# Self-attention projection weights loaded and split by column quarters, with the later quarters and the output weight moved into the first sequence's steps

A Trainium2 kernel in raw Bass, reviewed for correctness before it was run.

## The reference

~~~python
import numpy as np
import jax
import jax.numpy as jnp
def _softmax(x, axis=-1):
    return jax.nn.softmax(x, axis=axis)
def _gelu(x):
    return jax.nn.gelu(x, approximate=True)
def _silu(x):
    return jax.nn.silu(x)
def _sigmoid(x):
    return jax.nn.sigmoid(x)
def _layernorm(x, axis=-1, eps=1e-05):
    m = jnp.mean(x, axis=axis, keepdims=True)
    v = jnp.var(x, axis=axis, keepdims=True)
    return (x - m) / jnp.sqrt(v + eps)
def _scatter_add(tgt, idx, src, axis=0):
    return tgt.at[idx].add(src)
def _segment_sum(src, seg, n):
    return jax.ops.segment_sum(src, seg, n)
kernel_name = 'mk_xattn_seq_d1_seqx_r4_661fa9'
def setup_inputs(seed: int=0):
    np.random.seed(seed)
    _w = jnp.asarray
    def _rec_inputs():
        import jax
        import jax.numpy as jnp
        _rk = jax.random.key(seed)
        x = -0.0002928 + 1 * jax.random.normal(jax.random.fold_in(_rk, 1), (32, 256, 256), jnp.float32)
        _lenS = 256 - jax.random.randint(jax.random.fold_in(_rk, 7), (32,), 0, max(1, 256 // 4) + 1, jnp.int32)
        _lenS2 = 256 - jax.random.randint(jax.random.fold_in(_rk, 8), (32,), 0, max(1, 256 // 4) + 1, jnp.int32)
        _ctx_768P = jax.random.normal(jax.random.fold_in(_rk, 11), (32, 16, 192), jnp.float32)
        _ctx_768c = jax.random.dirichlet(jax.random.fold_in(_rk, 511), 0.3 * jnp.ones((16,), jnp.float32), (32, 256))
        _ctx_768t = jnp.einsum('bsk,bkd->bsd', _ctx_768c, _ctx_768P)
        _ctx_768t = _ctx_768t * jax.lax.rsqrt(jnp.mean(jnp.square(_ctx_768t)) + 1e-12) * 0.953939
        ctx_768 = -0.00423632 + 0.9977 * (_ctx_768t + 0.3 * jax.random.normal(jax.random.fold_in(_rk, 611), (32, 256, 192), jnp.float32))
        return (x, ctx_768)
    x, ctx_768 = _rec_inputs()
    def _L0_xattn_setup():
        import jax, jax.numpy as jnp
        import numpy as np
        DIM, HEADS, DHEAD, CTX_DIM = (256, 16, 64, 192)
        INNER = HEADS * DHEAD
        FF_HID = 4 * DIM
        EPS = 1e-05
        def _ln(x, g, b):
            mu = jnp.mean(x, axis=-1, keepdims=True)
            var = jnp.mean(jnp.square(x - mu), axis=-1, keepdims=True)
            return (x - mu) * jax.lax.rsqrt(var + EPS) * g + b
        def _attn(x, ctx, Wq, Wk, Wv, Wo, bo):
            b, n, _ = x.shape
            m = ctx.shape[1]
            q = (x @ Wq).reshape(b, n, HEADS, DHEAD)
            k = (ctx @ Wk).reshape(b, m, HEADS, DHEAD)
            v = (ctx @ Wv).reshape(b, m, HEADS, DHEAD)
            scale = DHEAD ** (-0.5)
            sim = jnp.einsum('bihd,bjhd->bhij', q, k) * scale
            attn = jax.nn.softmax(sim, axis=-1)
            out = jnp.einsum('bhij,bjhd->bihd', attn, v).reshape(b, n, INNER)
            return out @ Wo + bo
        key = jax.random.key(seed)
        ks = jax.random.split(key, 24)
        def w(k, shape, fan_in):
            return jax.random.normal(k, shape, jnp.float32) * fan_in ** (-0.5)
        inp = {'x': jax.random.normal(ks[0], (2, 512, DIM), jnp.float32), 'context': jax.random.normal(ks[1], (2, 77, CTX_DIM), jnp.float32), 'Wq1': w(ks[2], (DIM, INNER), DIM), 'Wk1': w(ks[3], (DIM, INNER), DIM), 'Wv1': w(ks[4], (DIM, INNER), DIM), 'Wo1': w(ks[5], (INNER, DIM), INNER), 'bo1': jnp.zeros((DIM,), jnp.float32), 'Wq2': w(ks[6], (DIM, INNER), DIM), 'Wk2': w(ks[7], (CTX_DIM, INNER), CTX_DIM), 'Wv2': w(ks[8], (CTX_DIM, INNER), CTX_DIM), 'Wo2': w(ks[9], (INNER, DIM), INNER), 'bo2': jnp.zeros((DIM,), jnp.float32), 'Wp': w(ks[10], (DIM, 2 * FF_HID), DIM), 'bp': jnp.zeros((2 * FF_HID,), jnp.float32), 'W2': w(ks[11], (FF_HID, DIM), FF_HID), 'b2': jnp.zeros((DIM,), jnp.float32), 'g1': jnp.ones((DIM,), jnp.float32), 'be1': jnp.zeros((DIM,), jnp.float32), 'g2': jnp.ones((DIM,), jnp.float32), 'be2': jnp.zeros((DIM,), jnp.float32), 'g3': jnp.ones((DIM,), jnp.float32), 'be3': jnp.zeros((DIM,), jnp.float32)}
        return inp
    _L0_xattn_all = _L0_xattn_setup()
    _L0_xattn_in = {k: v for k, v in _L0_xattn_all.items() if k in ('Wq1', 'Wk1', 'Wv1', 'Wo1', 'bo1', 'Wq2', 'Wk2', 'Wv2', 'Wo2', 'bo2', 'Wp', 'bp', 'W2', 'b2', 'g1', 'be1', 'g2', 'be2', 'g3', 'be3')}
    del _L0_xattn_all
    return {'x': x, 'ctx_768': ctx_768, 'L0_xattn_Wq1': _L0_xattn_in['Wq1'], 'L0_xattn_Wk1': _L0_xattn_in['Wk1'], 'L0_xattn_Wv1': _L0_xattn_in['Wv1'], 'L0_xattn_Wo1': _L0_xattn_in['Wo1'], 'L0_xattn_bo1': _L0_xattn_in['bo1'], 'L0_xattn_Wq2': _L0_xattn_in['Wq2'], 'L0_xattn_Wk2': _L0_xattn_in['Wk2'], 'L0_xattn_Wv2': _L0_xattn_in['Wv2'], 'L0_xattn_Wo2': _L0_xattn_in['Wo2'], 'L0_xattn_bo2': _L0_xattn_in['bo2'], 'L0_xattn_Wp': _L0_xattn_in['Wp'], 'L0_xattn_bp': _L0_xattn_in['bp'], 'L0_xattn_W2': _L0_xattn_in['W2'], 'L0_xattn_b2': _L0_xattn_in['b2'], 'L0_xattn_g1': _L0_xattn_in['g1'], 'L0_xattn_be1': _L0_xattn_in['be1'], 'L0_xattn_g2': _L0_xattn_in['g2'], 'L0_xattn_be2': _L0_xattn_in['be2'], 'L0_xattn_g3': _L0_xattn_in['g3'], 'L0_xattn_be3': _L0_xattn_in['be3']}
def reference(x, ctx_768, L0_xattn_Wq1, L0_xattn_Wk1, L0_xattn_Wv1, L0_xattn_Wo1, L0_xattn_bo1, L0_xattn_Wq2, L0_xattn_Wk2, L0_xattn_Wv2, L0_xattn_Wo2, L0_xattn_bo2, L0_xattn_Wp, L0_xattn_bp, L0_xattn_W2, L0_xattn_b2, L0_xattn_g1, L0_xattn_be1, L0_xattn_g2, L0_xattn_be2, L0_xattn_g3, L0_xattn_be3):
    import jax
    import jax.numpy as jnp
    def _L0_xattn_ref(x, context, Wq1, Wk1, Wv1, Wo1, bo1, Wq2, Wk2, Wv2, Wo2, bo2, Wp, bp, W2, b2, g1, be1, g2, be2, g3, be3):
        import jax, jax.numpy as jnp
        import numpy as np
        DIM, HEADS, DHEAD, CTX_DIM = (256, 16, 64, 192)
        INNER = HEADS * DHEAD
        FF_HID = 4 * DIM
        EPS = 1e-05
        def _ln(x, g, b):
            mu = jnp.mean(x, axis=-1, keepdims=True)
            var = jnp.mean(jnp.square(x - mu), axis=-1, keepdims=True)
            return (x - mu) * jax.lax.rsqrt(var + EPS) * g + b
        def _attn(x, ctx, Wq, Wk, Wv, Wo, bo):
            b, n, _ = x.shape
            m = ctx.shape[1]
            q = (x @ Wq).reshape(b, n, HEADS, DHEAD)
            k = (ctx @ Wk).reshape(b, m, HEADS, DHEAD)
            v = (ctx @ Wv).reshape(b, m, HEADS, DHEAD)
            scale = DHEAD ** (-0.5)
            sim = jnp.einsum('bihd,bjhd->bhij', q, k) * scale
            attn = jax.nn.softmax(sim, axis=-1)
            out = jnp.einsum('bhij,bjhd->bihd', attn, v).reshape(b, n, INNER)
            return out @ Wo + bo
        h = _ln(x, g1, be1)
        x = _attn(h, h, Wq1, Wk1, Wv1, Wo1, bo1) + x
        h = _ln(x, g2, be2)
        x = _attn(h, context, Wq2, Wk2, Wv2, Wo2, bo2) + x
        h = _ln(x, g3, be3)
        y = h @ Wp + bp
        a, gate = (y[..., :FF_HID], y[..., FF_HID:])
        x = a * jax.nn.gelu(gate, approximate=False) @ W2 + b2 + x
        return x
    x = _L0_xattn_ref(x, ctx_768, L0_xattn_Wq1, L0_xattn_Wk1, L0_xattn_Wv1, L0_xattn_Wo1, L0_xattn_bo1, L0_xattn_Wq2, L0_xattn_Wk2, L0_xattn_Wv2, L0_xattn_Wo2, L0_xattn_bo2, L0_xattn_Wp, L0_xattn_bp, L0_xattn_W2, L0_xattn_b2, L0_xattn_g1, L0_xattn_be1, L0_xattn_g2, L0_xattn_be2, L0_xattn_g3, L0_xattn_be3)
    return x
_drawn_inputs = setup_inputs
def setup_inputs(seed=0):
    import zlib
    import numpy as np
    out = dict(_drawn_inputs(seed))
    spreads = {'L0_xattn_bo1': (0.0, 0.1),
     'L0_xattn_bo2': (0.0, 0.1),
     'L0_xattn_bp': (0.0, 0.1),
     'L0_xattn_b2': (0.0, 0.1),
     'L0_xattn_g1': (1.0, 0.2),
     'L0_xattn_be1': (0.0, 0.1),
     'L0_xattn_g2': (1.0, 0.2),
     'L0_xattn_be2': (0.0, 0.368),
     'L0_xattn_g3': (1.0, 0.2),
     'L0_xattn_be3': (0.0, 0.1)}
    factors = {}
    for name, (base, spread) in spreads.items():
        noise = np.random.default_rng([zlib.crc32(name.encode()), seed]).standard_normal(out[name].shape)
        drawn = base * np.exp(spread * noise) if base else spread * noise
        out[name] = jnp.asarray(drawn.astype(out[name].dtype))
    for name, factor in factors.items():
        out[name] = (out[name] * factor).astype(out[name].dtype)
    return out
~~~

## The kernel before

This version passed the check below.

Parts that the change does not touch are left out, as marked.

~~~python
from contextlib import ExitStack
import concourse.bass as bass
from concourse import mybir
F32 = mybir.dt.float32
F32R = mybir.dt.float32r
ALU = mybir.AluOpType
ACT = mybir.ActivationFunctionType
AX_X = mybir.AxisListType.X
P = 128
DIM = 256
KT = DIM // P
SEQ = 256
TT = SEQ // P
HEADS = 16
DHEAD = 64
INNER = HEADS * DHEAD
PAIRS = HEADS // 2
CTX = 192
FF = 4 * DIM
EPS = 1e-5
SCALE = DHEAD ** -0.5
HEAD_ROWS = (slice(0, DHEAD), slice(DHEAD, P))
RING = 4
SCORES, EXPS, NORMED, TURNED, LOADED, WEIGHTED, PROJECTED = 1, 2, 3, 4, 6, 6, 8
QUAD = 32
QUADS = P // QUAD
TURN = 2 * TT * TT * QUAD
TURN_CONTEXT, TURN_H = 2, 4
V_COLS = INNER // 4
FIRST, LOOP, LAST, DRAIN, SEAM = range(5)
SELF, CROSS = range(2)
def counts(c):
    return not isinstance(c, int) or c > 0
def sequences(nc, eng, n, step):
    def sequence(b, part, stage):
        for p in range(0, PAIRS, 2):
# ... lines 37 to 63 left out
WEIGHTS = ("wq", "wk", "wv", "wo")
W_COLS = KT * INNER
class AttentionWeights:
    def __init__(self, buffer, loaded, hi_ready, lo_ready, sources):
        self.w_hi, self.w_lo, self.w_raw = buffer
        self.loaded, self.hi_ready, self.lo_ready = loaded, hi_ready, lo_ready
        self.sources = dict(zip(WEIGHTS, sources))
    def columns(self, w):
        i = WEIGHTS.index(w)
        return slice(i * W_COLS, (i + 1) * W_COLS)
    def hi(self, w):
        return self.w_hi[:, self.columns(w)]
    def lo(self, w):
        return self.w_lo[:, self.columns(w)]
    def raw(self, w):
        return self.w_raw[:, self.columns(w)]
    def count(self, w):
        return 48 if self.sources[w].shape[0] == CTX else 16
    def load(self, sp):
        for w, src in self.sources.items():
            dst = self.raw(w)
            if src.shape[0] == CTX:
                sp.dma_start(dst[:, 0:INNER], src[0:P, :]).then_inc(self.loaded[w], 16)
                sp.dma_start(dst[0:CTX - P, INNER:], src[P:CTX, :]).then_inc(self.loaded[w], 16)
                sp.dma_start(dst[CTX - P:P, INNER:], src[P:CTX, :]).then_inc(self.loaded[w], 16)
            else:
                sp.dma_start(dst.rearrange("p (k n) -> p k n", n=src.shape[1]),
                             src.rearrange("(k p) n -> p k n", p=P)).then_inc(self.loaded[w], 16)
    def split_high(self, act, w):
        act.wait_ge(self.loaded[w], self.count(w))
        act.activation(self.hi(w), self.raw(w), ACT.Copy,
                       scale=SCALE if w == "wq" else 1.0).then_inc(self.hi_ready[w], 1)
    def split_low(self, eng, w):
        eng.wait_ge(self.hi_ready[w], 1)
        if w == "wq":
            eng.scalar_tensor_tensor(self.lo(w), self.raw(w), SCALE, self.hi(w).bitcast(F32),
                                     ALU.mult, ALU.subtract).then_inc(self.lo_ready[w], 1)
        else:
            eng.tensor_tensor(self.lo(w), self.raw(w), self.hi(w).bitcast(F32),
                              ALU.subtract).then_inc(self.lo_ready[w], 1)
WP_PARTS = 4
class FeedForwardWeights:
    def __init__(self, buffer, loaded, hi_ready, lo_ready, wp, w2):
        self.loaded, self.hi_ready, self.lo_ready, self.wp, self.w2 = loaded, hi_ready, lo_ready, wp, w2
        self.hi, self.lo, self.raw = (b[:, 0:3 * W_COLS] for b in buffer)
        self.hi_free, _, self.raw_free = (b[:, 3 * W_COLS:4 * W_COLS] for b in buffer)
        self.wp_hi, self.wp_lo, self.raw_wp = (b[:, 0:2 * W_COLS] for b in buffer)
        self.w2_hi, self.w2_lo, self.raw_w2 = (b[:, 2 * W_COLS:3 * W_COLS] for b in buffer)
    def load(self, sp, i):
        if i < KT:
            sp.dma_start(self.raw_wp.rearrange("p (k n) -> p k n", k=KT)[:, i],
                         self.wp[i * P:(i + 1) * P, :]).then_inc(self.loaded["wp"], 16)
        else:
            sp.dma_start(self.raw_w2.rearrange("p (k n) -> p k n", n=DIM),
                         self.w2.rearrange("(k p) n -> p k n", p=P)).then_inc(self.loaded["w2"], 16)
    def part(self, i):
        n = 2 * W_COLS // WP_PARTS
        return slice(i * n, (i + 1) * n) if i < WP_PARTS else slice(2 * W_COLS, 3 * W_COLS)
    def split_high(self, act, i):
        if i < WP_PARTS:
            act.wait_ge(self.loaded["wp"], 16 * KT)
        else:
            act.wait_ge(self.loaded["w2"], 16)
        c = self.part(i)
        act.activation(self.hi[:, c], self.raw[:, c], ACT.Copy).then_inc(self.hi_ready, 1)
    def split_low(self, eng, i):
        eng.wait_ge(self.hi_ready, i + 1)
        c = self.part(i)
        eng.tensor_tensor(self.lo[:, c], self.raw[:, c], self.hi[:, c].bitcast(F32),
                          ALU.subtract).then_inc(self.lo_ready, 1)
GROUP = 2
GT = GROUP * TT
GTOK = GROUP * SEQ
HT = FF // P
DOWN = 2
FF_TURN = GT * KT * QUAD
class FeedForward:
    def __init__(self, nc, es, weights, x_in, bp, b2, gamma, beta):
        def sem(name):
            return es.enter_context(nc.semaphore("ff_" + name))
        def kept(name, shape, dt):
            return es.enter_context(nc.sbuf_tensor("ff_" + name, shape, dt))
# ... lines 146 to 157 left out
        with ExitStack() as overlay:
            def sb(name, shape, dt):
                return overlay.enter_context(nc.sbuf_tensor("ff_" + name, shape, dt))
# ... lines 161 to 175 left out
        self.turns = nc.dram_tensor("ff_turns", [QUADS, QUAD, QUADS, FF_TURN], F32).ap()
# ... lines 177 to 199 left out
    def norm_stats(self, nc, dve, b, parity):
        dve.wait_ge(self.x_loaded[parity], 8 * (b - parity) + 16)
        for t in range(GT):
            nc.vector.bn_stats(self.stats[:, t], self.xt[:, parity, t]).then_inc(self.stats_ready, 1)
        dve.wait_ge(self.stats_ready, GT * (b + 1))
        nc.vector.memset(self.pause[:], 0.0)
        for t in range(GT):
            nc.vector.bn_aggr(self.meanvar[:, t], self.stats[:, t]).then_inc(self.meanvar_ready, 1)
        dve.wait_ge(self.meanvar_ready, GT * (b + 1))
        nc.vector.tensor_scalar(self.var_eps[:], self.meanvar[:, :, 1], EPS, None, ALU.add).then_inc(self.var_ready, 1)
    def norm_power(self, pool, b):
        pool.wait_ge(self.var_ready, b + 1)
# ... lines 212 to 236 left out
    def scale_first(self, act, banks):
# ... lines 238 to 243 left out
        act.wait_ge(self.h_t_ready, 1)
        act.activation(self.h_hi[:, 0], self.h_t[:], ACT.Copy).then_inc(self.h_hi_ready, 1)
    def low_first(self, nc, dve):
        dve.wait_ge(self.h_hi_ready, 1)
        nc.vector.tensor_tensor(self.h_lo[:, 0], self.h_t[:], self.h_hi[:, 0].bitcast(F32),
                                ALU.subtract).then_inc(self.h_ready, 1)
def attention(nc, tag, x_in, ctx_in, x_out, weights, bo, gamma, beta, ff, y_stored):
    n = x_in[SELF].shape[0]
    with ExitStack() as es:
        def sb(name, shape, dt):
            return es.enter_context(nc.sbuf_tensor(tag + name, shape, dt))
        def bank(name, banks=1):
            return es.enter_context(nc.psum_tensor(tag + name, [P, banks * 512], F32))
        def sem(name):
            return es.enter_context(nc.semaphore(tag + name))
# ... lines 259 to 277 left out
        eps = sb("eps", [P, TT], F32)
        xres = sb("xres", [P, TT, DIM], F32)
        stats = sb("stats", [P, TT, 6], F32)
        meanvar = sb("meanvar", [P, TT, 2], F32)
        var_eps = sb("var_eps", [P, TT], F32)
        rstd = sb("rstd", [P, TT], F32)
        yout = sb("yout", [P, TT, DIM], F32)
        qk_hi = sb("qk_hi", [P, 2, 2 * SEQ], F32R)
        qk_lo = sb("qk_lo", [P, 2, 2 * SEQ], F32R)
# ... lines 287 to 290 left out
        turns = nc.dram_tensor(tag + "turns", [PAIRS, QUADS, QUAD, QUADS, TURN], F32).ap()
        neg_max = sb("neg_max", [P, 2, 2 * TT], F32)
        row_sum = sb("row_sum", [P, RING, 2 * TT], F32)
        row_inv = sb("row_inv", [P, RING, 2 * TT], F32)
        o_hi = sb("o_hi", [P, 2, SEQ], F32R)
        o_lo = sb("o_lo", [P, 2, SEQ], F32R)
        ps_qk = bank("ps_qk")
        ps_s = bank("ps_s", 4)
        ps_o = bank("ps_o")
        ps_y = bank("ps_y")
        ps_misc = bank("ps_misc")
        scores = ps_s[:].rearrange("p (s h t k) -> p s h t k", s=2, h=2, t=TT)
        scales_loaded = sem("scales_loaded")
        biases_loaded = sem("biases_loaded")
        ident_made = sem("ident_made")
        half_made = sem("half_made")
        x_loaded = sem("x_loaded")
        residual_loaded = sem("residual_loaded")
        ctx_loaded = sem("ctx_loaded")
        xres_ready = sem("xres_ready")
        stats_ready = sem("stats_ready")
        meanvar_ready = sem("meanvar_ready")
        var_ready = sem("var_ready")
        rstd_ready = sem("rstd_ready")
        centred = sem("centred")
# ... lines 316 to 349 left out
        def _(sp):
            def load_context(local):
                c = rows(ctx_in[local])
                sp.dma_start(ct[:, :, 0:CTX], c).then_inc(ctx_loaded, 16)
                sp.dma_start(ct[:, :, CTX:DIM], c[:, :, P:CTX]).then_inc(ctx_loaded, 16)
            def load_next(b, stage):
                local = b - n * stage
# ... lines 357 to 380 left out
            def step(b, p, part, stage):
# ... lines 382 to 386 left out
                for pair in (p, p + 1):
                    if alive(part, pair, TURNED):
                        store_turn(b, pair)
                if part == FIRST and p == 2:
                    weights[CROSS].load(sp)
                if part == SEAM and p >= 2:
                    sp.wait_ge(v_done, PAIRS // 2 * n)
                    sp.wait_ge(qk_done, PAIRS * n)
                    ff_w.load(sp, p // 2 - 1)
                if part in (LOOP, LAST, SEAM) and p == 6:
                    store(b - 1, stage_behind(part, stage))
                if part == SEAM and p == 0:
                    ff.load_consts(nc, sp)
                if part == DRAIN and p == 0:
                    ff.load_first(sp)
                if part != FIRST and p == 2:
                    if counts(c := 16 * (b - 1)):
                        sp.wait_ge(y_stored, c)
                    load_residual(b - 1, stage_behind(part, stage))
            sp.dma_start(xt[:], rows(x_in[SELF][0])).then_inc(x_loaded, 16)
            weights[SELF].load(sp)
            sequences(nc, sp, n, step)
            store(2 * n - 1, CROSS)
        @block.gpsimd
        def _(pool):
            make_identity(nc, pool, ident, ident_made)
            pool.memset(minus_half[:], -0.5).then_inc(half_made, 1)
            pool.memset(eps[:], EPS).then_inc(half_made, 1)
            pool.memset(ff.minus_half[:], -0.5).then_inc(half_made, 1)
            pool.wait_ge(half_made, 3)
            def norm_power(b):
                pool.wait_ge(meanvar_ready, TT * (b + 1))
                if counts(c := b):
# ... lines 420 to 423 left out
            def norm_apply(b):
                pool.wait_ge(rstd_ready, b + 1)
                if counts(c := b):
                    pool.wait_ge(h_transposed, c)
                mean = meanvar[:, :, 0:1].to_broadcast([P, TT, DIM])
                pool.tensor_tensor(xnorm[:], xt[:], mean, ALU.subtract).then_inc(centred, 1)
                pool.wait_ge(centred, b + 1)
                pool.tensor_tensor(xnorm[:], xnorm[:], rstd[:].unsqueeze(2).to_broadcast([P, TT, DIM]),
                                   ALU.mult).then_inc(xnorm_ready, 1)
            def low_h(b):
                pool.wait_ge(h_hi_ready, b + 1)
                pool.tensor_tensor(h_lo[:], h_t[:], h_hi[:].bitcast(F32), ALU.subtract).then_inc(h_ready, 1)
            def low_context(local):
                pool.wait_ge(c_hi_ready, local + 1)
                pool.tensor_tensor(c_lo[:], c_t[:, 0], c_hi[:, 0].bitcast(F32), ALU.subtract).then_inc(c_lo_ready, 1)
            def residual(b, stage):
                pool.wait_ge(residual_loaded, 16 * (b + 1))
                bias = bo_row[:, stage].unsqueeze(1).to_broadcast([P, TT, DIM])
                pool.tensor_tensor(xres[:], xres[:], bias, ALU.add).then_inc(xres_ready, 1)
            def normalise(b, p):
                s = PAIRS * b + p - NORMED
                slot = (p - NORMED) % RING
                pool.wait_ge(inv_ready, s + 1)
                scale = row_inv[:, slot].unsqueeze(2).to_broadcast([P, 2 * TT, SEQ])
                tile = probs[:, slot % 2].rearrange("p h t k -> p (h t) k")
                pool.tensor_tensor(tile, tile, scale, ALU.mult).then_inc(probs_ready, 1)
            def step(b, p, part, stage):
                for pair in (p, p + 1):
                    if alive(part, pair, NORMED):
                        normalise(b, pair)
                if part != FIRST and p == 4:
                    residual(b - 1, stage_behind(part, stage))
                if ahead(part, stage) and p == 2:
                    norm_power(b + 1)
                    norm_apply(b + 1)
                if second(b, stage) and p == 4:
                    weights[CROSS].split_low(pool, "wk")
                if part == LAST and stage == SELF and p == 4:
                    weights[CROSS].split_low(pool, "wo")
                if ahead(part, stage) and p == 6:
                    low_h(b + 1)
                    if stage_ahead(part, stage) == CROSS:
                        low_context(b + 1 - n)
                if part == DRAIN and p == 2:
                    ff.norm_power(pool, 0)
                if part == DRAIN and p in (2, 4):
                    for i in (p - 1, p):
                        ff_w.split_low(pool, i)
            norm_power(0)
            norm_apply(0)
            low_h(0)
            pool.wait_ge(h_ready, 1)
            weights[SELF].split_low(pool, "wo")
            pool.wait_ge(biases_loaded, 32)
            sequences(nc, pool, n, step)
        @block.scalar
        def _(act):
            with nc.allow_non_contiguous_dma(reason="columns of 128 scales"):
                for stage in (SELF, CROSS):
                    act.dma_start(gamma_c[:, stage], gamma[stage].rearrange("(k p) -> p k", p=P)
                                  ).then_inc(scales_loaded, 16)
                    act.dma_start(beta_c[:, stage], beta[stage].rearrange("(k p) -> p k", p=P)
                                  ).then_inc(scales_loaded, 16)
            for stage in (SELF, CROSS):
                act.dma_start(bo_row[:, stage], bo[stage].partition_broadcast(P)).then_inc(biases_loaded, 16)
            def exps(s, slot, h):
                act.wait_ge(neg_max_ready, 2 * s + h + 1)
                if counts(c := s - 1):
                    act.wait_ge(turned, c)
                for t in range(TT):
                    i = TT * h + t
                    last = act.activation(probs[:, slot % 2, h, t], scores[:, slot % 2, h, t], ACT.Exp,
                                          bias=neg_max[:, slot % 2, i:i + 1],
                                          accum_out=row_sum[:, slot, i:i + 1])
                last.then_inc(exps_done, 1)
            def scale_shift(b, stage):
# ... lines 500 to 502 left out
                for k in range(KT):
                    last = act.activation(h_t[:, k], ps_misc[:, k * SEQ:(k + 1) * SEQ], ACT.Identity,
                                          bias=beta_c[:, stage, k:k + 1],
                                          scale=gamma_c[:, stage, k:k + 1])
                last.then_inc(h_t_ready, 1)
            def high_h(b):
# ... lines 509 to 511 left out
                if counts(c := PAIRS // 2 * b):
                    act.wait_ge(v_done, c)
                act.activation(h_hi[:], h_t[:], ACT.Copy).then_inc(h_hi_ready, 1)
            def high_context(b):
                act.wait_ge(c_t_ready, b - n + 1)
                if counts(c := PAIRS * b):
                    act.wait_ge(qk_done, c)
                if counts(c := PAIRS // 2 * b):
                    act.wait_ge(v_done, c)
                act.activation(c_hi[:], c_t[:], ACT.Copy).then_inc(c_hi_ready, 1)
            def copy_v(b, p):
                quarter = p // 2
                act.wait_ge(v_done, PAIRS // 2 * b + quarter + 1)
                if counts(c := PAIRS * (b - 1) + p + 2):
                    act.wait_ge(pv_done, c)
                act.activation(v[:, :, quarter * V_COLS:(quarter + 1) * V_COLS],
                               ps_misc[:].rearrange("p (t n) -> p t n", n=V_COLS), ACT.Copy).then_inc(v_ready, 1)
            def high_o(b, p):
                act.wait_ge(pv_done, PAIRS * b + p - PROJECTED + 2)
                act.activation(o_hi[:].rearrange("p s q -> p (s q)"), ps_o[:], ACT.Copy).then_inc(o_hi_ready, 1)
            def high_parts(g, p):
                act.wait_ge(qk_done, g + 1)
                if counts(c := g - 1):
                    act.wait_ge(scores_done, c)
                act.activation(qk_hi[:, p % 2], ps_qk[:], ACT.Copy).then_inc(qk_hi_ready, 1)
            def step(b, p, part, stage):
                g = PAIRS * b + p
# ... lines 539 to 545 left out
                        exps(g - EXPS, (p - EXPS) % RING, h)
                if part != DRAIN:
                    if ahead(part, stage) and p == TURN_H:
                        scale_shift(b + 1, stage_ahead(part, stage))
                    if ahead(part, stage) and p == 6:
                        high_h(b + 1)
                        if stage_ahead(part, stage) == CROSS:
                            high_context(b + 1)
                    high_parts(g + 1, p + 1)
                if alive(part, p + 1, EXPS):
                    for h in range(2):
                        exps(g + 1 - EXPS, (p + 1 - EXPS) % RING, h)
                if second(b, stage) and p in (0, 2):
                    weights[CROSS].split_high(act, WEIGHTS[p // 2])
                if part == LAST and stage == SELF and p in (0, 2):
                    weights[CROSS].split_high(act, WEIGHTS[2 + p // 2])
                if part == DRAIN and p < 6:
                    for i in ((0,), (1, 2), (3, 4))[p // 2]:
                        ff_w.split_high(act, i)
                if part == DRAIN and p == 4:
                    ff.scale_first(act, (ps_qk, ps_misc))
            weights[SELF].split_high(act, "wq")
            weights[SELF].split_high(act, "wk")
            act.wait_ge(scales_loaded, 64)
            scale_shift(0, SELF)
            high_h(0)
            weights[SELF].split_high(act, "wv")
            weights[SELF].split_high(act, "wo")
            sequences(nc, act, n, step)
        @block.vector
        def _(dve):
            def norm_stats(b):
                dve.wait_ge(x_loaded, 16 * (b + 1))
                for t in range(TT):
                    nc.vector.bn_stats(stats[:, t], xt[:, t]).then_inc(stats_ready, 1)
                dve.wait_ge(stats_ready, TT * (b + 1))
                nc.vector.memset(pause[:], 0.0)
                for t in range(TT):
                    nc.vector.bn_aggr(meanvar[:, t], stats[:, t]).then_inc(meanvar_ready, 1)
            def context_copy(local):
                dve.wait_ge(c_transposed, local + 1)
                nc.vector.tensor_copy(c_t[:].rearrange("p k q -> p (k q)"), ps_misc[:]).then_inc(c_t_ready, 1)
            def output(b):
                dve.wait_ge(wo_done, PAIRS * (b + 1))
                dve.wait_ge(xres_ready, b + 1)
                nc.vector.tensor_tensor(yout[:].rearrange("p t d -> p (t d)"), ps_y[:],
                                        xres[:].rearrange("p t d -> p (t d)"), ALU.add).then_inc(y_added, 1)
            def low_context(local):
                dve.wait_ge(c_hi_ready, local + 1)
                nc.vector.tensor_tensor(c_hi[64:P, 1], c_t[64:P, 1], c_hi[64:P, 1].bitcast(F32),
                                        ALU.subtract).then_inc(c_packed_ready, 1)
            def maxima(s, slot, h):
                r = slice(TT * h, TT * h + TT)
# ... lines 599 to 601 left out
            def low_parts(g, p):
# ... lines 603 to 606 left out
                nc.vector.tensor_tensor(qk_lo[:, slot], ps_qk[:], qk_hi[:, slot].bitcast(F32),
                                        ALU.subtract).then_inc(qk_ready, 1)
            def turn(b, p):
                s = PAIRS * b + p - TURNED
# ... lines 611 to 617 left out
            def inverse(b, p):
                s = PAIRS * b + p - NORMED
                slot = (p - NORMED) % RING
                dve.wait_ge(exps_done, 2 * s + 2)
                nc.vector.reciprocal(row_inv[:, slot], row_sum[:, slot]).then_inc(inv_ready, 1)
            def low_o(b, p):
                dve.wait_ge(o_hi_ready, PAIRS // 2 * b + (p - PROJECTED) // 2 + 1)
                nc.vector.tensor_tensor(o_lo[:].rearrange("p s q -> p (s q)"), ps_o[:],
                                        o_hi[:].rearrange("p s q -> p (s q)").bitcast(F32),
                                        ALU.subtract).then_inc(o_ready, 1)
            def step(b, p, part, stage):
                g = PAIRS * b + p
# ... lines 630 to 635 left out
                if part != DRAIN:
                    low_parts(g, p)
                if part != FIRST and p == 6:
                    output(b - 1)
                if alive(part, p + 1, TURNED):
# ... lines 641 to 646 left out
                    maxima(g - SCORES, (p - SCORES) % 2, 0)
                if part != DRAIN:
                    low_parts(g + 1, p + 1)
                if ahead(part, stage) and p == TURN_CONTEXT and stage_ahead(part, stage) == CROSS:
                    context_copy(b + 1 - n)
                if alive(part, p, SCORES):
                    maxima(g - SCORES, (p - SCORES) % 2, 1)
                if ahead(part, stage) and p == 6 and stage_ahead(part, stage) == CROSS:
                    low_context(b + 1 - n)
                if alive(part, p + 1, SCORES):
                    for h in range(2):
                        maxima(g + 1 - SCORES, (p + 1 - SCORES) % 2, h)
                if second(b, stage) and p == 4:
                    weights[CROSS].split_low(nc.vector, "wq")
                if part == LAST and stage == SELF and p == 4:
                    weights[CROSS].split_low(nc.vector, "wv")
                if part == DRAIN and p == 0:
                    ff_w.split_low(nc.vector, 0)
                    ff.norm_stats(nc, dve, 0, 0)
                if part == DRAIN and p == 2:
                    ff.norm_apply(nc, dve, 0, 0)
                if part == DRAIN and p == 4:
                    ff.low_first(nc, dve)
            norm_stats(0)
            for w in ("wq", "wk", "wv"):
                weights[SELF].split_low(nc.vector, w)
            sequences(nc, dve, n, step)
        @block.tensor
        def _(pe):
            def terms(stage, source_h, w):
                hi, lo = by_k[stage][w]
                if source_h:
                    for k in range(KT):
                        yield h_hi[:, k], hi[:, k]
                        yield h_hi[:, k], lo[:, k]
                    for k in range(KT):
                        yield h_lo[:, k], hi[:, k]
                else:
                    yield c_hi[:, 0], hi[:, 0]
                    yield c_hi[:, 0], lo[:, 0]
                    yield c_hi[:, 1], hi[:, 1]
                    yield c_hi[:, 1], lo[:, 1]
                    yield c_lo[:], hi[:, 0]
            def project_pair(out, p, stage, source_h, w, h_count=None, c_count=None):
                passes = list(terms(stage, source_h, w))
                for i, (a, m) in enumerate(passes):
                    if h_count is not None and i == 2 * KT:
                        pe.wait_ge(h_ready, h_count)
                    if c_count is not None and i == len(passes) - 1:
                        pe.wait_ge(c_lo_ready, c_count)
                    last = nc.tensor.matmul(out, m[:, p * P:(p + 1) * P], a, start=i == 0, stop=i == len(passes) - 1)
                return last
            def project_v(b, p, part, stage):
                quarter = p // 2
                if counts(c := PAIRS // 2 * b + quarter):
                    pe.wait_ge(v_ready, c)
                if ahead(part, stage) and p == TURN_CONTEXT + 2 and stage_ahead(part, stage) == CROSS:
                    pe.wait_ge(c_t_ready, b + 2 - n)
                if ahead(part, stage) and p == TURN_H + 2:
                    pe.wait_ge(h_t_ready, b + 2)
                if part in (FIRST, SEAM) and p == 0:
                    pe.wait_ge(weights[stage].lo_ready["wv"], 1)
                passes = list(terms(stage, stage == SELF, "wv"))
                for t in range(TT):
                    for j, (a, m) in enumerate(passes):
                        last = nc.tensor.matmul(ps_misc[:, t * V_COLS:(t + 1) * V_COLS], a[:, t * P:(t + 1) * P],
                                                m[:, quarter * V_COLS:(quarter + 1) * V_COLS],
                                                start=j == 0, stop=j == len(passes) - 1)
                last.then_inc(v_done, 1)
            def transposes(src, done):
                for k in range(KT):
                    for t in range(TT):
                        last = nc.tensor.transpose(ps_misc[:, k * SEQ + t * P:k * SEQ + (t + 1) * P],
                                                   src[:, t, k * P:(k + 1) * P], ident[:])
                last.then_inc(done, 1)
            def transpose_h(b, stage):
                pe.wait_ge(xnorm_ready, b + 1)
                if counts(c := PAIRS // 2 * b - 1):
                    pe.wait_ge(v_ready, c)
                if stage == CROSS:
                    pe.wait_ge(c_t_ready, b - n + 1)
                transposes(xnorm, h_transposed)
            def transpose_context(b):
                pe.wait_ge(ctx_loaded, 32 * (b - n + 1))
                pe.wait_ge(v_ready, PAIRS // 2 * b - 2)
                transposes(ct, c_transposed)
            def project_qk(b, p, part, stage):
                pe.wait_ge(h_hi_ready, b + 1)
                if counts(c := PAIRS * b + p):
                    pe.wait_ge(qk_ready, c)
                if part in (FIRST, SEAM) and p == 0:
                    pe.wait_ge(weights[stage].lo_ready["wq"], 1)
                project_pair(ps_qk[:, 0:SEQ], p, stage, True, "wq", b + 1 if p == 0 else None)
                if part in (FIRST, SEAM) and p == 0:
                    pe.wait_ge(weights[stage].lo_ready["wk"], 1)
                first = stage == CROSS and p == 0
                if first:
                    pe.wait_ge(c_packed_ready, b - n + 1)
                project_pair(ps_qk[:, SEQ:2 * SEQ], p, stage, stage == SELF, "wk",
                             c_count=b - n + 1 if first else None).then_inc(qk_done, 1)
            def score(b, p):
                s = PAIRS * b + p - SCORES
                slot = (p - SCORES) % 2
                pe.wait_ge(qk_ready, s + 1)
                if counts(c := 2 * (s - 1)):
                    pe.wait_ge(exps_done, c)
                passes = ((qk_hi, qk_hi), (qk_lo, qk_hi), (qk_hi, qk_lo))
# ... lines 754 to 762 left out
            def weigh(b, p):
                q = (p - WEIGHTED) % PAIRS
                seq = b if p >= WEIGHTED else b - 1
                pe.wait_ge(v_ready, PAIRS // 2 * seq + q // 2 + 1)
                if counts(c := PAIRS // 2 * b + (p - WEIGHTED) // 2):
# ... lines 768 to 780 left out
            def project_out(b, p, stage):
                q = p % PAIRS
                if q == 0:
                    pe.wait_ge(weights[stage].lo_ready["wo"], 1)
                pe.wait_ge(o_ready, PAIRS // 2 * b + (p - PROJECTED) // 2 + 1)
                for t in range(TT):
# ... lines 787 to 817 left out
def feed_forward(nc, tag, f, x_out, before, before_count):
    n = f.x.shape[0]
    x_in, weights = f.x, f.weights
    with ExitStack() as es:
        def bank(name, banks=1):
            return es.enter_context(nc.psum_tensor(tag + name, [P, banks * 512], F32))
        def sem(name):
            return es.enter_context(nc.semaphore(tag + name))
# ... lines 826 to 849 left out
        def rows(group):
            return group.rearrange("(t p) d -> p t d", p=P)
        def groups(eng, step):
            for j in range(HT):
                step(0, 0, j, FIRST)
# ... lines 855 to 865 left out
        def _(sp):
            def load(b, parity):
                if counts(c := b - 1):
                    sp.wait_ge(xnorm_ready, c)
# ... lines 870 to 920 left out
        def _(act):
            act.wait_ge(f.consts_loaded, 64)
            def step(b, parity, j, part):
# ... lines 924 to 933 left out
                if counts(c := i - 1):
                    act.wait_ge(down_done, c)
                act.activation(u_hi[:, slot], gated[:, slot], ACT.Copy).then_inc(u_hi_ready, 1)
            groups(act, step)
        @block.vector
        def _(dve):
# ... lines 940 to 947 left out
            def split_h(b, parity):
                dve.wait_ge(h_t_ready, b + 1)
                if counts(c := HT * (b - 1)):
                    dve.wait_ge(a_done, c)
                nc.vector.tensor_copy(h_hi[:, parity], h_t[:]).then_inc(h_hi_ready, 1)
                dve.wait_ge(h_hi_ready, b + 1)
                nc.vector.tensor_tensor(h_lo[:, parity], h_t[:], h_hi[:, parity].bitcast(F32),
                                        ALU.subtract).then_inc(h_ready, 1)
            dve.wait_ge(f.consts_loaded, 64)
            def step(b, parity, j, part):
                i = HT * b + j
                slot = j % 2
                if part != DRAIN:
# ... lines 961 to 964 left out
                    nc.vector.scalar_tensor_tensor(gated[:, slot], ps_a[slot][:], bp_c[:, j:j + 1], gelu[:, slot],
                                                   ALU.add, ALU.mult).then_inc(gated_ready, 1)
                if j == DOWN - 1 and part != FIRST:
                    dve.wait_ge(down_done, HT * b)
# ... lines 969 to 975 left out
                if part != DRAIN:
# ... lines 977 to 979 left out
                    nc.vector.tensor_tensor(u_lo[:, slot], gated[:, slot], u_hi[:, slot].bitcast(F32),
                                            ALU.subtract).then_inc(u_ready, 1)
                if part in (FIRST, LOOP):
                    if j == 1:
# ... lines 984 to 992 left out
        def _(pe):
# ... lines 994 to 998 left out
            def step(b, parity, j, part):
                i = HT * b + j
                slot = j % 2
                if part != DRAIN:
                    pe.wait_ge(h_ready, b + 1)
                    if part == FIRST and j == 0:
                        pe.wait_ge(weights.lo_ready, WP_PARTS + 1)
                    if counts(c := i - 1):
                        pe.wait_ge(gelu_ready, c)
# ... lines 1008 to 1025 left out
_W = "L0_xattn_"
_INS = ["x", "ctx_768"] + [_W + w for w in (
    "Wq1", "Wk1", "Wv1", "Wo1", "bo1", "Wq2", "Wk2", "Wv2", "Wo2", "bo2", "Wp", "bp", "W2", "b2",
    "g1", "be1", "g2", "be2", "g3", "be3")]
def block_program(nc, a, out):
    x1 = nc.dram_tensor("after_self_attention", a["x"].shape, F32).ap()
    x2 = nc.dram_tensor("after_cross_attention", a["x"].shape, F32).ap()
    w = {k[len(_W):]: v for k, v in a.items() if k.startswith(_W)}
    with ExitStack() as es:
        w_split = []
        for i in range(2):
            with nc.sbuf_tensor(f"w_raw{i}", [P, len(WEIGHTS) * W_COLS], F32) as w_raw:
                pass
            w_lo = es.enter_context(nc.sbuf_tensor(f"w_lo{i}", [P, len(WEIGHTS) * W_COLS], F32R))
            w_hi = es.enter_context(nc.sbuf_tensor(f"w_hi{i}", [P, len(WEIGHTS) * W_COLS], F32R))
            w_split.append((w_hi, w_lo, w_raw))
        def sems(tag, names):
            return {k: es.enter_context(nc.semaphore(f"{tag}_{k}")) for k in names}
# ... lines 1044 to 1051 left out
        y_stored = es.enter_context(nc.semaphore("y_stored"))
# ... lines 1053 to 1056 left out
def kernel(**inputs):
# ... lines 1058 to 1062 left out
    for name in _INS:
        arrays["in_" + name] = np.ascontiguousarray(inputs[name])
        aps[name] = nc.dram_tensor("in_" + name, arrays["in_" + name].shape, F32, kind="ExternalInput").ap()
    out = nc.dram_tensor("out", arrays["in_x"].shape, F32, kind="ExternalOutput").ap()
# ... lines 1067 to 1070 left out
~~~

## The change

The start-up of the self-attention stage is shortened. Wq, Wk and Wv are fetched in four column quarters, and only quarter 0 of each is split into high and low parts before the pipeline starts. Quarters 1 to 3 are split at the end of steps p = 0, 2 and 4 of the first sequence, just ahead of the head pairs that use them, and Wo is split at p = 6. The scale and shift loads get one semaphore per stage, so the first normalisation waits only for its own vectors.

~~~diff
--- before.py
+++ after.py
@@ -88,8 +88,30 @@
                 sp.dma_start(dst[CTX - P:P, INNER:], src[P:CTX, :]).then_inc(self.loaded[w], 16)
             else:
                 sp.dma_start(dst.rearrange("p (k n) -> p k n", n=src.shape[1]),
                              src.rearrange("(k p) n -> p k n", p=P)).then_inc(self.loaded[w], 16)
+    def quarter(self, source, w, i):
+        return source(w).rearrange("p (k n) -> p k n", k=KT)[:, :, i * V_COLS:(i + 1) * V_COLS]
+    def load_quarters(self, sp):
+        for i in range(4):
+            for w in WEIGHTS[:3]:
+                src = self.sources[w].rearrange("(k p) n -> p k n", p=P)
+                sp.dma_start(self.quarter(self.raw, w, i), src[:, :, i * V_COLS:(i + 1) * V_COLS]
+                             ).then_inc(self.loaded[w], 16)
+        sp.dma_start(self.raw("wo").rearrange("p (k n) -> p k n", n=DIM),
+                     self.sources["wo"].rearrange("(k p) n -> p k n", p=P)).then_inc(self.loaded["wo"], 16)
+    def split_high_quarter(self, act, w, i):
+        act.wait_ge(self.loaded[w], 16 * (i + 1))
+        act.activation(self.quarter(self.hi, w, i), self.quarter(self.raw, w, i), ACT.Copy,
+                       scale=SCALE if w == "wq" else 1.0).then_inc(self.hi_ready[w], 1)
+    def split_low_quarter(self, eng, w, i):
+        eng.wait_ge(self.hi_ready[w], i + 1)
+        lo, raw, hi = (self.quarter(s, w, i) for s in (self.lo, self.raw, self.hi))
+        if w == "wq":
+            eng.scalar_tensor_tensor(lo, raw, SCALE, hi.bitcast(F32), ALU.mult, ALU.subtract
+                                     ).then_inc(self.lo_ready[w], 1)
+        else:
+            eng.tensor_tensor(lo, raw, hi.bitcast(F32), ALU.subtract).then_inc(self.lo_ready[w], 1)
     def split_high(self, act, w):
         act.wait_ge(self.loaded[w], self.count(w))
         act.activation(self.hi(w), self.raw(w), ACT.Copy,
                        scale=SCALE if w == "wq" else 1.0).then_inc(self.hi_ready[w], 1)
@@ -299,9 +321,9 @@
         ps_o = bank("ps_o")
         ps_y = bank("ps_y")
         ps_misc = bank("ps_misc")
         scores = ps_s[:].rearrange("p (s h t k) -> p s h t k", s=2, h=2, t=TT)
-        scales_loaded = sem("scales_loaded")
+        scales_loaded = (sem("self_scales_loaded"), sem("cross_scales_loaded"))
         biases_loaded = sem("biases_loaded")
         ident_made = sem("ident_made")
         half_made = sem("half_made")
         x_loaded = sem("x_loaded")
@@ -403,9 +425,9 @@
                     if counts(c := 16 * (b - 1)):
                         sp.wait_ge(y_stored, c)
                     load_residual(b - 1, stage_behind(part, stage))
             sp.dma_start(xt[:], rows(x_in[SELF][0])).then_inc(x_loaded, 16)
-            weights[SELF].load(sp)
+            weights[SELF].load_quarters(sp)
             sequences(nc, sp, n, step)
             store(2 * n - 1, CROSS)
         @block.gpsimd
         def _(pool):
@@ -455,8 +477,10 @@
                     residual(b - 1, stage_behind(part, stage))
                 if ahead(part, stage) and p == 2:
                     norm_power(b + 1)
                     norm_apply(b + 1)
+                if part == FIRST and p == 6:
+                    weights[SELF].split_low(pool, "wo")
                 if second(b, stage) and p == 4:
                     weights[CROSS].split_low(pool, "wk")
                 if part == LAST and stage == SELF and p == 4:
                     weights[CROSS].split_low(pool, "wo")
@@ -472,19 +496,18 @@
             norm_power(0)
             norm_apply(0)
             low_h(0)
             pool.wait_ge(h_ready, 1)
-            weights[SELF].split_low(pool, "wo")
             pool.wait_ge(biases_loaded, 32)
             sequences(nc, pool, n, step)
         @block.scalar
         def _(act):
             with nc.allow_non_contiguous_dma(reason="columns of 128 scales"):
                 for stage in (SELF, CROSS):
                     act.dma_start(gamma_c[:, stage], gamma[stage].rearrange("(k p) -> p k", p=P)
-                                  ).then_inc(scales_loaded, 16)
+                                  ).then_inc(scales_loaded[stage], 16)
                     act.dma_start(beta_c[:, stage], beta[stage].rearrange("(k p) -> p k", p=P)
-                                  ).then_inc(scales_loaded, 16)
+                                  ).then_inc(scales_loaded[stage], 16)
             for stage in (SELF, CROSS):
                 act.dma_start(bo_row[:, stage], bo[stage].partition_broadcast(P)).then_inc(biases_loaded, 16)
             def exps(s, slot, h):
                 act.wait_ge(neg_max_ready, 2 * s + h + 1)
@@ -554,8 +577,13 @@
                     high_parts(g + 1, p + 1)
                 if alive(part, p + 1, EXPS):
                     for h in range(2):
                         exps(g + 1 - EXPS, (p + 1 - EXPS) % RING, h)
+                if part == FIRST:
+                    for w in WEIGHTS[:3] if p < 6 else ():
+                        weights[SELF].split_high_quarter(act, w, p // 2 + 1)
+                    if p == 6:
+                        weights[SELF].split_high(act, "wo")
                 if second(b, stage) and p in (0, 2):
                     weights[CROSS].split_high(act, WEIGHTS[p // 2])
                 if part == LAST and stage == SELF and p in (0, 2):
                     weights[CROSS].split_high(act, WEIGHTS[2 + p // 2])
@@ -563,15 +591,15 @@
                     for i in ((0,), (1, 2), (3, 4))[p // 2]:
                         ff_w.split_high(act, i)
                 if part == DRAIN and p == 4:
                     ff.scale_first(act, (ps_qk, ps_misc))
-            weights[SELF].split_high(act, "wq")
-            weights[SELF].split_high(act, "wk")
-            act.wait_ge(scales_loaded, 64)
+            weights[SELF].split_high_quarter(act, "wq", 0)
+            weights[SELF].split_high_quarter(act, "wk", 0)
+            act.wait_ge(scales_loaded[SELF], 32)
             scale_shift(0, SELF)
             high_h(0)
-            weights[SELF].split_high(act, "wv")
-            weights[SELF].split_high(act, "wo")
+            weights[SELF].split_high_quarter(act, "wv", 0)
+            act.wait_ge(scales_loaded[CROSS], 32)
             sequences(nc, act, n, step)
         @block.vector
         def _(dve):
             def norm_stats(b):
@@ -655,8 +683,11 @@
                     low_context(b + 1 - n)
                 if alive(part, p + 1, SCORES):
                     for h in range(2):
                         maxima(g + 1 - SCORES, (p + 1 - SCORES) % 2, h)
+                if part == FIRST and p < 6:
+                    for w in WEIGHTS[:3]:
+                        weights[SELF].split_low_quarter(nc.vector, w, p // 2 + 1)
                 if second(b, stage) and p == 4:
                     weights[CROSS].split_low(nc.vector, "wq")
                 if part == LAST and stage == SELF and p == 4:
                     weights[CROSS].split_low(nc.vector, "wv")
@@ -667,10 +698,10 @@
                     ff.norm_apply(nc, dve, 0, 0)
                 if part == DRAIN and p == 4:
                     ff.low_first(nc, dve)
             norm_stats(0)
-            for w in ("wq", "wk", "wv"):
-                weights[SELF].split_low(nc.vector, w)
+            for w in WEIGHTS[:3]:
+                weights[SELF].split_low_quarter(nc.vector, w, 0)
             sequences(nc, dve, n, step)
         @block.tensor
         def _(pe):
             def terms(stage, source_h, w):
@@ -703,10 +734,10 @@
                 if ahead(part, stage) and p == TURN_CONTEXT + 2 and stage_ahead(part, stage) == CROSS:
                     pe.wait_ge(c_t_ready, b + 2 - n)
                 if ahead(part, stage) and p == TURN_H + 2:
                     pe.wait_ge(h_t_ready, b + 2)
-                if part in (FIRST, SEAM) and p == 0:
-                    pe.wait_ge(weights[stage].lo_ready["wv"], 1)
+                if part == FIRST or part == SEAM and p == 0:
+                    pe.wait_ge(weights[stage].lo_ready["wv"], quarter + 1)
                 passes = list(terms(stage, stage == SELF, "wv"))
                 for t in range(TT):
                     for j, (a, m) in enumerate(passes):
                         last = nc.tensor.matmul(ps_misc[:, t * V_COLS:(t + 1) * V_COLS], a[:, t * P:(t + 1) * P],
@@ -733,13 +764,13 @@
             def project_qk(b, p, part, stage):
                 pe.wait_ge(h_hi_ready, b + 1)
                 if counts(c := PAIRS * b + p):
                     pe.wait_ge(qk_ready, c)
-                if part in (FIRST, SEAM) and p == 0:
-                    pe.wait_ge(weights[stage].lo_ready["wq"], 1)
+                if part == FIRST or part == SEAM and p == 0:
+                    pe.wait_ge(weights[stage].lo_ready["wq"], p // 2 + 1)
                 project_pair(ps_qk[:, 0:SEQ], p, stage, True, "wq", b + 1 if p == 0 else None)
-                if part in (FIRST, SEAM) and p == 0:
-                    pe.wait_ge(weights[stage].lo_ready["wk"], 1)
+                if part == FIRST or part == SEAM and p == 0:
+                    pe.wait_ge(weights[stage].lo_ready["wk"], p // 2 + 1)
                 first = stage == CROSS and p == 0
                 if first:
                     pe.wait_ge(c_packed_ready, b - n + 1)
                 project_pair(ps_qk[:, SEQ:2 * SEQ], p, stage, stage == SELF, "wk",
~~~

## The check

The check is the build for the chip, then a run in the instruction-level simulator with its race detector on. The run must end, and the outputs must be finite and agree with the reference within bounds. The ways it can end:

A. it passes
B. a data race: two accesses to the same memory (SBUF, PSUM or DRAM) that nothing orders, a PSUM bank conflict among them
C. a semaphore race: a wait that different increments can meet, or an increment or clear that is not ordered with a wait and can change what the wait sees
D. deadlock or hang: instructions wait on each other for ever, whether the build finds the cycle, the simulator stops, or the run times out
E. NaN or inf turns up in an output or on the way
F. wrong values: finite, but they differ from the reference by more than the check allows
G. a read of memory that was never written or still holds another tile's data, or an access out of bounds
H. the build refuses the kernel: no space, an operand or instruction that the hardware rules do not allow, or a check of the builder such as low-precision accumulation
I. the chip stops the program with an error

## The review, before the run

**Load semaphores (highest risk).** `load_quarters` issues twelve quarter DMAs from SP, then Wo, with no wait between them. The four quarters of one weight all do `.then_inc(self.loaded[w], 16)` on one semaphore, which ends at 64. ACT consumes them with `act.wait_ge(self.loaded[w], 16 * (i + 1))`, so the thresholds are 16, 32, 48 and 64.

Only 64 means that every issued DMA has landed. When ACT waits for 16 on `loaded["wq"]`, nothing stops quarters 1 to 3 from being in flight too. The Trainium skill's page "DMA: Bandwidth & Descriptors" says a DMA's 16 is made of separate increments from up to 16 engines. It adds that completion is not FIFO per issuing engine, and that two in-flight DMAs on one semaphore can meet a wait before the first has landed.

Each quarter is a 128-partition transfer, so it can spread over 16 engines. Fifteen increments from quarter 0 plus one from quarter 1 make 16. ACT would then read `raw` quarter 0 with one engine's share still missing. The same holds at 32 and 48, giving nine ambiguous waits over wq, wk and wv. SP queue order does not close this, and no consumer wait stands between the issues.

The visible code elsewhere avoids this pattern:
- `load` issues three DMAs for a CTX weight but waits for 48, the full sum.
- wp waits for `16 * KT`, again the full sum.
- The feed-forward `x_loaded` is kept per parity.
- This change splits `scales_loaded` in two, so each wait for 32 covers both of its DMAs.

The weight quarters got no such split.

**hi_ready and lo_ready.** ACT alone increments `hi_ready[w]`, in order: quarter 0 in the prologue, then 1, 2, 3 at p = 0, 2, 4. DVE waits `i + 1` and alone increments `lo_ready` for wq, wk and wv. PE waits `p // 2 + 1` or `quarter + 1`. A pair uses 128 columns and a quarter is 256, so the index is right. In SEAM at p = 0 the threshold is 1, as before. Safe.

**Deadlock.** PE at p = 2 needs the quarter that DVE splits at the end of step 0. That needs ACT's end of step 0, which needs only pairs 0 and 1. For Wo, ACT's split at p = 6 follows `exps` for pair 5. That needs pair 3 turned, hence pool's `normalise` for pair 3, which stands before pool's Wo split. `high_h(b + 1)` precedes ACT's Wo split, and pool's `low_h(b + 1)` follows its own. No cycle found. `project_out` first needs Wo in sequence 1, since PROJECTED is 8.

**In-place low parts.** `w_raw` is released before `w_lo` is allocated, so the two appear to share bytes. `lo` and `raw` use the same quarter view, and `hi_ready` orders ACT's read before DVE's overwrite. Other quarters are interleaved but disjoint bytes. `copy_v` already writes strided quarters of `v`. Safe apart from the load wait.

**Buffer reuse by the feed-forward weights.** SP waits for all `v_done` and `qk_done` of the self stage. PE's projections waited for every quarter in FIRST. Safe.

**Shapes and numerics.** Self weights have 256 rows, so the two-slab view is right for wq, wk and wv. Wo keeps its single DMA and a wait of 16. SCALE is still applied in both halves of wq. The arithmetic is unchanged.

**Scales.** ACT waits for both stage semaphores at 32 before the sequences begin. Safe.

**Least trust:** `act.wait_ge(self.loaded[w], 16 * (i + 1))`, first reached at wq quarter 0. One semaphore per weight and quarter would close it. A detector could report the resulting unordered read of `raw` as a data race instead, or a FIFO queue model could let it through.

Chances: A 14%, B 8%, C 70%, D 3%, E 1%, F 1%, G 1%, H 2%, I 0%.

Forecast: C.

## The result

The version failed with a semaphore race.

~~~text
SemaphoreRace: Activation (I-965) waits for semaphore $100 self_loaded_wq >= 16, which can be met by SP (I-53) (incremented it to 16) and also by SP (I-56) (incremented it to 32): on hardware the wait may pass after either.
~~~

## The repair

A later version passed the same check. Against the failing version:

~~~diff
--- before.py
+++ after.py
@@ -85,28 +85,28 @@
             if src.shape[0] == CTX:
                 sp.dma_start(dst[:, 0:INNER], src[0:P, :]).then_inc(self.loaded[w], 16)
                 sp.dma_start(dst[0:CTX - P, INNER:], src[P:CTX, :]).then_inc(self.loaded[w], 16)
                 sp.dma_start(dst[CTX - P:P, INNER:], src[P:CTX, :]).then_inc(self.loaded[w], 16)
             else:
                 sp.dma_start(dst.rearrange("p (k n) -> p k n", n=src.shape[1]),
                              src.rearrange("(k p) n -> p k n", p=P)).then_inc(self.loaded[w], 16)
     def quarter(self, source, w, i):
         return source(w).rearrange("p (k n) -> p k n", k=KT)[:, :, i * V_COLS:(i + 1) * V_COLS]
-    def load_quarters(self, sp):
+    def load_quarters(self, sp, quarter_loaded):
         for i in range(4):
             for w in WEIGHTS[:3]:
                 src = self.sources[w].rearrange("(k p) n -> p k n", p=P)
                 sp.dma_start(self.quarter(self.raw, w, i), src[:, :, i * V_COLS:(i + 1) * V_COLS]
-                             ).then_inc(self.loaded[w], 16)
+                             ).then_inc(quarter_loaded[w][i], 16)
         sp.dma_start(self.raw("wo").rearrange("p (k n) -> p k n", n=DIM),
                      self.sources["wo"].rearrange("(k p) n -> p k n", p=P)).then_inc(self.loaded["wo"], 16)
-    def split_high_quarter(self, act, w, i):
-        act.wait_ge(self.loaded[w], 16 * (i + 1))
+    def split_high_quarter(self, act, w, i, quarter_loaded):
+        act.wait_ge(quarter_loaded[w][i], 16)
         act.activation(self.quarter(self.hi, w, i), self.quarter(self.raw, w, i), ACT.Copy,
                        scale=SCALE if w == "wq" else 1.0).then_inc(self.hi_ready[w], 1)
     def split_low_quarter(self, eng, w, i):
         eng.wait_ge(self.hi_ready[w], i + 1)
         lo, raw, hi = (self.quarter(s, w, i) for s in (self.lo, self.raw, self.hi))
         if w == "wq":
             eng.scalar_tensor_tensor(lo, raw, SCALE, hi.bitcast(F32), ALU.mult, ALU.subtract
                                      ).then_inc(self.lo_ready[w], 1)
         else:
@@ -317,18 +317,19 @@
         o_hi = sb("o_hi", [P, 2, SEQ], F32R)
         o_lo = sb("o_lo", [P, 2, SEQ], F32R)
         ps_qk = bank("ps_qk")
         ps_s = bank("ps_s", 4)
         ps_o = bank("ps_o")
         ps_y = bank("ps_y")
         ps_misc = bank("ps_misc")
         scores = ps_s[:].rearrange("p (s h t k) -> p s h t k", s=2, h=2, t=TT)
         scales_loaded = (sem("self_scales_loaded"), sem("cross_scales_loaded"))
+        quarter_loaded = {w: [sem(f"self_{w}_quarter_{i}_loaded") for i in range(4)] for w in WEIGHTS[:3]}
         biases_loaded = sem("biases_loaded")
         ident_made = sem("ident_made")
         half_made = sem("half_made")
         x_loaded = sem("x_loaded")
         residual_loaded = sem("residual_loaded")
         ctx_loaded = sem("ctx_loaded")
         xres_ready = sem("xres_ready")
         stats_ready = sem("stats_ready")
         meanvar_ready = sem("meanvar_ready")
@@ -420,19 +421,19 @@
                 if part == SEAM and p == 0:
                     ff.load_consts(nc, sp)
                 if part == DRAIN and p == 0:
                     ff.load_first(sp)
                 if part != FIRST and p == 2:
                     if counts(c := 16 * (b - 1)):
                         sp.wait_ge(y_stored, c)
                     load_residual(b - 1, stage_behind(part, stage))
             sp.dma_start(xt[:], rows(x_in[SELF][0])).then_inc(x_loaded, 16)
-            weights[SELF].load_quarters(sp)
+            weights[SELF].load_quarters(sp, quarter_loaded)
             sequences(nc, sp, n, step)
             store(2 * n - 1, CROSS)
         @block.gpsimd
         def _(pool):
             make_identity(nc, pool, ident, ident_made)
             pool.memset(minus_half[:], -0.5).then_inc(half_made, 1)
             pool.memset(eps[:], EPS).then_inc(half_made, 1)
             pool.memset(ff.minus_half[:], -0.5).then_inc(half_made, 1)
             pool.wait_ge(half_made, 3)
@@ -574,36 +575,36 @@
                         high_h(b + 1)
                         if stage_ahead(part, stage) == CROSS:
                             high_context(b + 1)
                     high_parts(g + 1, p + 1)
                 if alive(part, p + 1, EXPS):
                     for h in range(2):
                         exps(g + 1 - EXPS, (p + 1 - EXPS) % RING, h)
                 if part == FIRST:
                     for w in WEIGHTS[:3] if p < 6 else ():
-                        weights[SELF].split_high_quarter(act, w, p // 2 + 1)
+                        weights[SELF].split_high_quarter(act, w, p // 2 + 1, quarter_loaded)
                     if p == 6:
                         weights[SELF].split_high(act, "wo")
                 if second(b, stage) and p in (0, 2):
                     weights[CROSS].split_high(act, WEIGHTS[p // 2])
                 if part == LAST and stage == SELF and p in (0, 2):
                     weights[CROSS].split_high(act, WEIGHTS[2 + p // 2])
                 if part == DRAIN and p < 6:
                     for i in ((0,), (1, 2), (3, 4))[p // 2]:
                         ff_w.split_high(act, i)
                 if part == DRAIN and p == 4:
                     ff.scale_first(act, (ps_qk, ps_misc))
-            weights[SELF].split_high_quarter(act, "wq", 0)
-            weights[SELF].split_high_quarter(act, "wk", 0)
+            weights[SELF].split_high_quarter(act, "wq", 0, quarter_loaded)
+            weights[SELF].split_high_quarter(act, "wk", 0, quarter_loaded)
             act.wait_ge(scales_loaded[SELF], 32)
             scale_shift(0, SELF)
             high_h(0)
-            weights[SELF].split_high_quarter(act, "wv", 0)
+            weights[SELF].split_high_quarter(act, "wv", 0, quarter_loaded)
             act.wait_ge(scales_loaded[CROSS], 32)
             sequences(nc, act, n, step)
         @block.vector
         def _(dve):
             def norm_stats(b):
                 dve.wait_ge(x_loaded, 16 * (b + 1))
                 for t in range(TT):
                     nc.vector.bn_stats(stats[:, t], xt[:, t]).then_inc(stats_ready, 1)
                 dve.wait_ge(stats_ready, TT * (b + 1))
~~~

## Which parts matter

Each of these was run through the same check:

- only the part of the repair at lines 326 to 326 (from `biases_loaded = sem("biases_loaded")`) of the failing version: failed with a semaphore race, as before

## Why

**The fault.** `load_quarters` issues the four quarter loads of each of Wq, Wk and Wv with `.then_inc(self.loaded[w], 16)`, so the four DMAs of one weight share one semaphore. SP waits for nothing between the twelve issues. ACT then takes the quarters one at a time with `act.wait_ge(self.loaded[w], 16 * (i + 1))`. That threshold assumes that the count reaches 16 only when quarter 0 has landed, 32 only when quarters 0 and 1 have, and so on. Nothing in the code makes the DMAs finish in issue order.

**How the message arises.** The wait named is on `self_loaded_wq >= 16`. The only wait with that threshold on that semaphore is `split_high_quarter(act, "wq", 0)` in the ACT prologue. The inner loop issues wq, wk, wv for each `i`, so the second increment of `self_loaded_wq` is three DMAs after the first. This fits I-53 as quarter 0 and I-56 as quarter 1. Both can be in flight when ACT waits. The detector therefore sees two increments that can meet one wait: the one that took the count to 16 and the one that took it to 32.

By the same arithmetic the thresholds 16, 32 and 48 are ambiguous for each of the three weights, nine waits in all. 64, the sum of all four loads, has one meaning. The message names one of the nine; no report for the other eight is shown.

**What the repair does.** Two changes work together:
- The increment becomes `.then_inc(quarter_loaded[w][i], 16)`.
- The wait becomes `act.wait_ge(quarter_loaded[w][i], 16)`.

Each of the twelve semaphores now receives one DMA's 16, and its one wait asks for all of it. No other DMA can contribute. This cures the fault and does more than silence the check, because a full count now means that this quarter has landed.

The declaration of `quarter_loaded` only creates the semaphores. Run alone, it failed with a semaphore race as before, as it must, since nothing used them yet. The new parameter and the changed calls in the SP and ACT blocks only carry the dictionary to where it is used. Changing the increment without the wait would leave ACT waiting on a semaphore that nothing increments. Changing the wait without the increment would do the same on the new semaphores. Neither was run.

The repair leaves the rest of the change untouched, and that version passed. This covers the per-stage `scales_loaded`, the `lo_ready` thresholds on PE, the low splits on DVE and the later split of Wo on ACT and Pool. None of them had part in the failure.

**Not settled.** No run shows wrong data, so how often a quarter would be read early is unknown. Waiting for 64 before the first split should also remove the ambiguity, but it would give up the overlap of the first splits with the later loads (not run).

## On a chip

It can do harm on a chip: the Trainium skill's page "DMA: Bandwidth & Descriptors" says that a DMA's 16 is made of increments from engines that finish independently, and reports stale partitions measured on trn2 when two DMAs in flight shared a semaphore. Here ACT could split a quarter of `raw` of which one engine's share has not landed. No chip run of this kernel is shown, so how often that would happen is unknown.

## The review in hindsight

The review was right in cause, letter and place. The deciding step was to set the issue side against the wait side: "no wait between them" for the twelve loads, then thresholds of 16, 32, 48 and 64, and the remark that "Only 64 means that every issued DMA has landed". It named the exact first wait, wq quarter 0, which the tool then reported.

It refused to accept the queue's order as a guarantee ("SP queue order does not close this"). It also compared the waits with the older loads, which ask for the full sum (48, `16 * KT`). That comparison made the new partial waits stand out.

Its proposed cure, "One semaphore per weight and quarter", is what the repair does. The places it closed as safe, such as `hi_ready` and `lo_ready`, the Wo order and the scales, are unchanged in the version that passed.

## What to carry to other kernels

When one large load is cut into pieces so that work can start sooner, check whether the pieces still share a semaphore. A wait for part of the total is sound if each later piece is issued only behind that wait, or behind a wait for the pieces it counts. Otherwise wait for the full sum of everything issued, or give each piece in flight its own semaphore. Issue order on one queue does not make the count follow the pieces, whereas counts raised in order by one compute engine, as `hi_ready` is here, passed the check.
